# A change to a kernel

A Trainium2 kernel in Tile for eight cores. Each change is traced through the code before it is run; then its result is given, and at the end why.

## The inputs

From the reference program:

~~~python
kernel_name = 'mk_perceiver_d1_seqx_r2_d97167'
~~~

The reference program's inputs, by name, type and shape, before any split over the cores:

~~~text
x: bfloat16 [2, 512, 512]
ctx_1024: bfloat16 [2, 8192, 512]
L0_xattn_hW: bfloat16 [512, 512]
L0_xattn_hb: bfloat16 [512]
L0_xattn_cW: bfloat16 [512, 512]
L0_xattn_cb: bfloat16 [512]
L0_xattn_qW: bfloat16 [512, 512]
L0_xattn_qb: bfloat16 [512]
L0_xattn_kW: bfloat16 [512, 512]
L0_xattn_kb: bfloat16 [512]
L0_xattn_vW: bfloat16 [512, 512]
L0_xattn_vb: bfloat16 [512]
L0_xattn_oW: bfloat16 [512, 512]
L0_xattn_ob: bfloat16 [512]
L0_attn_A_log: bfloat16 [512, 16]
L0_attn_B_param: bfloat16 [512, 16]
L0_attn_C_param: bfloat16 [512, 16]
L0_attn_log_dt: bfloat16 [512]
L0_attn_in_w: bfloat16 [1024, 512]
L0_attn_in_b: bfloat16 [1024]
L0_attn_out_w: bfloat16 [512, 512]
L0_attn_out_b: bfloat16 [512]
L0_attn_ln_g: bfloat16 [512]
L0_attn_ln_b: bfloat16 [512]
L0_ffn_gate_w: bfloat16 [512, 8]
L0_ffn_gate_b: bfloat16 [8]
L0_ffn_expert_w: bfloat16 [8, 512, 512]
L0_ffn_expert_b: bfloat16 [8, 512]
~~~

## The kernel

This version passes the check below. Parts that the changes do not touch are left out, as marked.

~~~python
import math
import numpy as np
import ml_dtypes
from concourse import mybir, bass
from concourse.libnrt import PhysicalAddress, get_dma_mask_from_physical, logical_to_physical_core_id
from concourse.kernels.custom_comms.operand import DstId, remote_transfer
Pool = mybir.EngineType.Pool
BF = mybir.dt.bfloat16
F32 = mybir.dt.float32
U32 = mybir.dt.uint32
ACT = mybir.ActivationFunctionType
OP = mybir.AluOpType
AX = mybir.AxisListType
SCALE = 1.0 / math.sqrt(512.0)
EPS = 1e-5
NPBF = ml_dtypes.bfloat16
def input_shard_spec():
    tok = ("core_b", "hbm")
    every = ("core_a", "core_b", "hbm")
    return {
        "x": ("core_a", tok, None),
        "ctx_1024": ("core_a", tok, None),
        "L0_xattn_oW": (every, None),
        "L0_attn_in_w": (every, None),
        "L0_attn_out_w": (every, None),
        "L0_attn_A_log": (tok, None),
        "L0_attn_B_param": (tok, None),
        "L0_attn_C_param": (tok, None),
        "L0_attn_log_dt": (tok,),
    }
def _phys(arm, r):
    lg = arm.logical - arm.logical % 8 + r
    return logical_to_physical_core_id(lg % 128, arm.node_id_4, trn_type="TRN2")
def _lanes(arm, peers, per):
    ps = arm.pa.phys
    free = {r: get_dma_mask_from_physical(ps, _phys(arm, r)) for r in peers}
    taken, got = 0, {}
    for r in sorted(peers, key=lambda r: (bin(free[r]).count("1"), r)):
        m = [e for e in range(16) if (free[r] & ~taken) >> e & 1][:per]
        assert len(m) == per
        got[r] = sum(1 << e for e in m)
        taken |= got[r]
    return got
def _send(cc, arm, moves, per, sem):
    lanes = _lanes(arm, list(moves), per)
    out = []
    for r, (src, dst) in moves.items():
        pa = PhysicalAddress.from_phys(_phys(arm, r), node_id=arm.node_id_4)
        out.append(remote_transfer(
            dst_ids=[DstId(rid=pa.rid, pnc=pa.pnc)], dma_engine_mask=lanes[r],
            remote_sem=sem.sem, src=src, dst=dst))
    cc.remote_dma_fused(out)
# ... lines 53 to 65 left out
def kernel(tc, ins, outs):
    nc = tc.nc
    I = lambda n: ins[n]
    X = lambda n: ins["L0_xattn_" + n]
    S = lambda n: ins["L0_attn_" + n]
    Mo = lambda n: ins["L0_ffn_" + n]
    out = outs[0]
    V, A, G, PE, SP = nc.vector, nc.scalar, nc.gpsimd, nc.tensor, nc.sync
    SPE = mybir.EngineType.SP
# ... lines 75 to 83 left out
    with tc.sbuf_pool(name="sb", bufs=1) as sb, \
# ... lines 85 to 91 left out
        def t(shape, dt, name, tag=None):
            return sb.tile(shape, dt, name=name, tag=tag or name)
        def bank(pool, shape, dt, name, tag):
            return pool.tile(shape, dt, name=name, tag=tag)
        def after(dma, ins_name):
            tc.add_manual_dep(dma.ins, ins_name, mybir.DependencyInfo(
                mybir.DependencyClass.Sync, mybir.DependencyReason.DATA))
            return dma
        x_sb = t([128, 512], BF, "x_sb")
        idb = t([128, 128], BF, "idb")
        hq = t([128, 2, 4, 512], BF, "hq", "A8")
        kc = t([128, 2, 4, 512], BF, "kc", "B8")
        ctxN = t([128, 16, 512], BF, "ctxN")
        bv = t([8, 128], BF, "bv")
        bv2 = t([20, 128], BF, "bv2")
        cst = t([128, 276], F32, "cst_sb")
        idf = cst[:, 148:276]
        ssm = t([16, 3, 128], BF, "ssm")
        ldt = t([16, 8], BF, "ldt")
        def wload(eng, src, dst):
            return eng.dma_start(out=dst, in_=src.rearrange("(c p) i -> p c i", p=128))
        def bload(eng, src, lo, n):
            b = bv[lo:lo + n, :] if lo < 8 else bv2[lo - 8:lo - 8 + n, :]
            eng.dma_start(out=b, in_=src.rearrange("(c p) -> c p", p=128))
        SP.dma_start(out=x_sb[:], in_=I("x")[0])
        A.dma_start(out=idb[:], in_=idb_d[:, :])
        hview = X("hW").rearrange("(c p) i -> p c i", p=128)
        SP.dma_start(out=hq[:, 0, 0:2], in_=hview[:, 0:2])
        SP.dma_start(out=hq[:, 0, 2:4], in_=hview[:, 2:4])
        wload(SP, X("qW"), hq[:, 1])
        bload(A, X("hb"), 0, 4)
        bload(A, X("qb"), 4, 4)
        A.preload_act_table_set("natural_log_exp_and_others")
        wload(SP, X("kW"), kc[:, 0])
        wload(SP, X("cW"), kc[:, 1])
        cview = I("ctx_1024")[0].rearrange("(p k) d -> p k d", k=16)
        for c in range(4):
            SP.dma_start(out=ctxN[:, 4 * c:4 * c + 4, :], in_=cview[:, 4 * c:4 * c + 4, :])
        G.dma_start(out=ldt[:], in_=S("log_dt").rearrange("(g c) -> g c", g=16))
        for k, nme in enumerate(("A_log", "B_param", "C_param")):
            G.dma_start(out=ssm[:, k, :], in_=S(nme).rearrange("(g c) n -> g (c n)", g=16))
        bload(G, X("vb"), 8, 4)
        bload(G, S("ln_g"), 12, 4)
        bload(G, S("ln_b"), 16, 4)
        bload(G, S("in_b"), 20, 8)
        G.dma_start(out=cst[:], in_=cst_d[:, :])
        hW, qW, kW, cW = hq[:, 0], hq[:, 1], kc[:, 0], kc[:, 1]
        qg = t([128, 4, 4, 128], BF, "qg")
        wg = t([128, 8, 1280], BF, "wg")
        orx = t([128, 3, 516], mybir.dt.uint16, "orx")
        urx = t([128, 4, 128], BF, "urx")
        yrx = t([128, 4, 128], BF, "yrx")
        frx = [t([128, 8, 256], BF, "frx0"), t([128, 8, 256], BF, "frx1")]
        epsc = t([128, 2], F32, "epsc")
        V.memset(epsc[:, 0:1], EPS)
        V.memset(epsc[:, 1:2], EPS * EPS)
        zero = t([128, 512], BF, "zero", "sh9")
        V.memset(zero[:], 0.0)
        pz = bank(psA, [128, 512], F32, "ps_warm", "a")
        for _ in range(7):
            PE.matmul(pz[:], zero[:, 0:128], zero[:], start=True, stop=True)
        with tc.collective(replica_groups=[list(range(8))],
                           shared_outs=[qg[:], wg[:], orx[:], urx[:], yrx[:], frx[0][:], frx[1][:]], sems=7) as cc:
            sQ, sW, sO, sU, sY, sF, sG = cc.sems
            def stats(src, name):
                st = wk.tile([128, 6], F32, name=name + "_st", tag="st")
                V.bn_stats(st[:], src)
                mv = t([128, 2], F32, name + "_mv")
                V.bn_aggr(mv[:], st[:])
                return mv
            def stats2(src, name):
                st = wk.tile([128, 2, 6], F32, name=name + "_st", tag="st2")
                for h in range(2):
                    V.bn_stats(st[:, h], src[:, 256 * h:256 * h + 256])
                mv = t([128, 2], F32, name + "_mv")
                V.bn_aggr(mv[:], st[:])
                return mv
            def rsqrt(var, mul, add, name):
                a = wk.tile([128, 1], F32, name=name + "_a", tag="rsq")
                A.activation(a[:], var, ACT.Ln, scale=mul, bias=epsc[:, add:add + 1])
                r = t([128, 1], F32, name)
                A.activation(r[:], a[:], ACT.Exp, scale=-0.5)
                return r
            def center(dst, src, mv, r):
                return V.tensor_scalar(dst, src, mv[:, 0:1], r[:], OP.subtract, OP.mult)
            def transp(src_of, n, ident, name, width=128, pool="t"):
                ps = bank({"t": psT, "s": psS, "a": psA}[pool], [128, n, width], BF, name, pool)
                for k in range(n):
                    PE.transpose(ps[:, k, :], src_of(k), ident)
                return ps
# ... lines 182 to 191 left out
            v3 = lambda ap: ap.rearrange("g (c n) -> g c n", c=8)
            def ssm_a():
                dtb = dt[:].unsqueeze(2).to_broadcast([16, 8, 16])
                A.activation(dt[:], ldt[:], ACT.Exp)
                A.activation(lc[:, 0, :], ssm[:, 0, :], ACT.Exp)
                G.tensor_scalar(dt[:], dt[:], 1e-4, 1.0, OP.max, OP.min)
                G.tensor_tensor(v3(lc[:, 0, :]), v3(lc[:, 0, :]), dtb, OP.mult)
                G.tensor_scalar(lc[:, 0, :], lc[:, 0, :], -1.0, math.log(1e-8), OP.mult, OP.max)
                G.tensor_scalar(lc[:, 0, :], lc[:, 0, :], -1e-8, None, OP.min)
                G.tensor_tensor(lc[:, 1, :], ssm[:, 2, :], ssm[:, 1, :], OP.mult)
                G.tensor_tensor(v3(lc[:, 1, :]), v3(lc[:, 1, :]), dtb, OP.mult)
            lam8 = lambda h, n: lct[:, 0, 8 * h:8 * h + 8].unsqueeze(2).to_broadcast([128, 8, n])
            j8 = cst[:, 0:128].unsqueeze(1).to_broadcast([128, 8, 128])
            def ssm_a2():
                ps = bank(psT, [128, 2, 16], F32, "ps_lc", "t")
                for k in range(2):
                    PE.transpose(ps[:, k, :], lc[:, k, :], idf[:16, :16])
                A.copy(lct[:], ps[:])
            def ssm_b():
                lam = lct[:, 0, :]
                for h in range(2):
                    G.tensor_tensor(e1[:, 8 * h:8 * h + 8], j8, lam8(h, 128), OP.mult)
                G.tensor_tensor(e2[:], cst[:, 128:132].unsqueeze(1).to_broadcast([128, 16, 4]),
                                lam.unsqueeze(2).to_broadcast([128, 16, 4]), OP.mult)
            def ssm_b2():
                A.activation(e2[:], e2[:], ACT.Exp)
                G.tensor_tensor(e2[:], e2[:], lct[:, 1, :].unsqueeze(2).to_broadcast([128, 16, 4]), OP.mult)
                for c in range(8):
                    G.tensor_scalar(bd[:, :, c, :], e2[:], cst[:, 132 + c:133 + c], None, OP.mult)
                bdf = bd[:].rearrange("p g c i -> p g (c i)")
                G.tensor_copy(bdb[:, 0], bdf)
                G.tensor_tensor(bdb[:, 1], bdf, bdb[:, 0], OP.subtract)
            def ssm_c(h):
                A.activation(e1b[:, 8 * h:8 * h + 8], e1[:, 8 * h:8 * h + 8], ACT.Exp)
# ... lines 226 to 230 left out
            def wT(w, r, name, ks):
                for c in ks:
                    ps = transp(lambda k: w[:, c, 128 * k:128 * k + 128], 4, idb[:], name + "_ps", pool="s")
                    (V.tensor_copy if c % 2 else A.copy)(r[:, :, 128 * c:128 * c + 128], ps[:])
            def lin(lhs_of, rhs, name, pool="a"):
                r = [bank({"t": psT, "a": psA}[pool], [128, 2, 128], F32, name, pool) for _ in range(2)]
                for f, ks in ((0, (0, 1)), (2, (0, 1)), (0, (2, 3)), (1, range(4)), (2, (2, 3)), (3, range(4))):
                    for k in ks:
                        PE.matmul(r[f // 2][:, f % 2, :], lhs_of(k, f), rhs[:, k, :], start=(k == 0), stop=(k == 3))
                return r
            def evac(dst, ps, bias=None):
                for h in range(2):
                    if bias is None:
                        r = V.tensor_copy(dst[:, 2 * h:2 * h + 2], ps[h][:])
                    else:
                        r = V.tensor_tensor(dst[:, 2 * h:2 * h + 2], ps[h][:],
                                            bias[:, 2 * h:2 * h + 2].unsqueeze(2).to_broadcast([128, 2, 128]), OP.add)
                return r
            hWT = t([128, 4, 512], BF, "hWT", "b0")
            qWT = t([128, 4, 512], BF, "qWT", "b1")
            wT(hW, hWT, "hWT", range(2))
            ps = transp(lambda k: xn[:, 128 * k:128 * k + 128], 4, idb[:], "ps_xnT")
            xnT = t([128, 4, 128], BF, "xnT", "sh1")
            V.tensor_copy(xnT[:], ps[:])
            wT(hW, hWT, "hWT", range(2, 4))
            psb = bank(psT, [128, 8], BF, "ps_bv", "t")
            PE.transpose(psb[:], bv[0:8, :], idb[:8, :8])
            bcol = t([128, 28], F32, "bcol")
            V.tensor_copy(bcol[:, 0:8], psb[:])
            ps = lin(lambda k, f: hWT[:, k, 128 * f:128 * f + 128], xnT, "ps_h")
            hT = t([128, 4, 128], BF, "hT", "sh2")
            evac(hT, ps, bcol[:, 0:4])
            wT(qW, qWT, "qWT", range(4))
            ps = lin(lambda k, f: qWT[:, k, 128 * f:128 * f + 128], hT, "ps_q", "t")
            qT32 = t([128, 4, 128], F32, "qT32", "f2k")
            qT = t([128, 4, 128], BF, "qT", "sh3")
            evac(qT, ps, bcol[:, 4:8])
            for f in range(4):
                A.activation(qT32[:, f], ps[f // 2][:, f % 2], ACT.Identity, bias=bcol[:, 4 + f:5 + f])
            ssm_a()
            ps = lin(lambda k, f: kW[:, k, 128 * f:128 * f + 128], qT, "ps_t")
            tT = t([128, 4, 128], BF, "tT", "sh4")
            evac(tT, ps)
            ps = lin(lambda k, f: cW[:, k, 128 * f:128 * f + 128], tT, "ps_qp", "t")
            qpT = t([128, 4, 128], BF, "qpT")
            qp_done = evac(qpT, ps).ins.name
            def peer(me, d):
                return me - me % 4 + ((me % 4) ^ d)
            for arm in tc.SwitchCoreId([Pool], n=512):
                me = arm.logical % 8
                _send(cc, arm, {peer(me, d): (qpT[:], qg[:, d]) for d in (1, 2, 3)}, 4, sQ)
            cc.wait_inc(sQ, 12, acquire=[qg[:]])
            vW = t([128, 2, 4, 512], BF, "vW_sb", "k8")[:, 0]
            oWs = t([64, 512], BF, "oWs", "sh6")
            inWs = t([128, 512], BF, "inWs", "f2kb")
            outWs = t([64, 512], BF, "outWs", "sh8")
            after(SP.dma_start(out=oWs[:], in_=X("oW")[:, :]), qp_done)
            SP.dma_start(out=inWs[:], in_=S("in_w")[:, :])
            SP.dma_start(out=outWs[:], in_=S("out_w")[:, :])
            wload(SP, X("vW"), vW)
            def rowload(src, n, name):
                b = t([128, n], BF, name)
                SP.dma_start(out=b[:], in_=src.partition_broadcast(128))
                return b
            cb_bc = rowload(X("cb")[:], 512, "cb_bc")
            ob_bc = rowload(X("ob")[:], 512, "ob_bc")
            inbr = t([1, 512], BF, "inbr")
            SP.dma_start(out=inbr[:], in_=S("in_b")[0:512].unsqueeze(0))
            ones1 = t([1, 128], BF, "ones1")
            G.memset(ones1[:], 1.0)
            outb_bc = rowload(S("out_b")[:], 512, "outb_bc")
            gb_bc = rowload(Mo("gate_b")[:], 8, "gb_bc")
            def ssm_k():
                ps = bank(psS, [128, 16, 32], F32, "ps_k", "s")
                for g in range(16):
                    for h in range(2):
                        PE.matmul(ps[:, g, :], e1b[:, g, :], bdb[:, h, g, :], start=(h == 0), stop=(h == 1))
                kv = ps[:].rearrange("p g (c i) -> p i g c", i=4)
                for i in range(4):
                    A.copy(kt_sb[:, i, :].rearrange("p (g c) -> p g c", c=8), kv[:, i])
            def dft(src, h, name, pool="a"):
                ps = bank({"t": psT, "a": psA}[pool], [128, 2, 2, 128], F32, name, pool)
                for ri in range(2):
                    for f in range(2):
                        lo = 512 * ri + 256 * h + 128 * f
                        for i in range(4):
                            PE.matmul(ps[:, ri, f, :], fwd[:, i, lo:lo + 128], src[:, i, :], start=(i == 0), stop=(i == 3))
                return ps
            def ssm_f(h, kk, ps):
                A.copy(kk[:, h, 0], ps[:])
                A.copy(kk[:, h, 1, 0], ps[:, 1])
                A.copy(kk[:, h, 1, 1], ps[:, 0])
                if h == 0:
                    A.mul(kk[0:1, 0, 0, 1, 0, :], ps[0:1, 1, 0, :], 0.0)
                    A.mul(kk[0:1, 0, 1, 0, 0, :], ps[0:1, 1, 0, :], 0.0)
                    A.copy(kk[0:1, 0, 1, 1, 0, :], ps[0:1, 1, 0, :])
            gw_b = t([128, 4, 8], BF, "gw_b")
            SP.dma_start(out=gw_b[:], in_=Mo("gate_w").rearrange("(c p) e -> p c e", p=128))
            eb = t([8, 512], BF, "eb")
            SP.dma_start(out=eb[:], in_=Mo("expert_b")[:, :])
            ew = t([128, 8, 4, 512], BF, "ew")
            def eload(lo, hi, dep=None):
                for e in range(lo, hi):
                    d_ = SP.dma_start(out=ew[:, e], in_=Mo("expert_w")[e].rearrange("(c p) o -> p c o", p=128))
                    if dep:
                        after(d_, dep)
            eload(0, 1)
            ctxT = t([128, 4, 2048], BF, "ctxT")
            qsrc = lambda d: qpT[:] if d == 0 else qg[:, d]
            st = {}
            def ctx_k(kt, pool, eng):
                ps = transp(lambda d: ctxN[:, kt, 128 * d:128 * d + 128], 4, idb[:], "ps_ctxT", pool=pool)
                eng(ctxT[:, :, 128 * kt:128 * kt + 128], ps[:])
            def begin(d):
                st[d] = dict(mx=wk.tile([128, 4], F32, name=f"mx{d}", tag="mx"), sc=[],
                             o=t([128, 516 if d else 4], mybir.dt.uint16, f"o_sb{d}"))
            def score(d, c, pool="s"):
                ps = bank({"s": psS, "a": psA}[pool], [128, 512], F32, f"ps_s{d}", pool)
                for k in range(4):
                    PE.matmul(ps[:], qsrc(d)[:, k, :], ctxT[:, k, 512 * c:512 * c + 512], start=(k == 0), stop=(k == 3))
                st[d]["sm"] = V.tensor_reduce(st[d]["mx"][:, c:c + 1], ps[:], AX.X, OP.max).ins.name
                st[d]["sc"].append(ps)
            def soft(d):
                s = st[d]
                s["ml"] = ml = s["o"][:, -4:].bitcast(F32)
                nm = wk.tile([128, 1], F32, name=f"nm{d}", tag="nm")
                V.tensor_reduce(nm[:], s["mx"][:], AX.X, OP.max)
                s["nm"] = V.tensor_scalar(nm[:], nm[:], -SCALE, None, OP.mult).ins.name
                V.tensor_scalar(ml[:, 0:1], nm[:], -1.0, None, OP.mult)
                s["ls"] = wk.tile([128, 4], F32, name=f"ls{d}", tag="ls")
                s["p"] = t([128, 2048], BF, f"p_sb{d}", f"b{d % 2}")
                for c in range(4):
                    A.activation(s["p"][:, 512 * c:512 * c + 512], s["sc"][c][:], ACT.Exp, bias=nm[:], scale=SCALE,
                                 accum_out=s["ls"][:, c:c + 1])
            def ptrans(d):
                s = st[d]
                s["pt"] = t([128, 16, 128], BF, f"pt{d}", ("A8", "b4", "b5", "b4")[d])
                for h in range(2):
                    ps = bank(psT, [128, 8, 128], BF, "ps_pt", "t")
                    for k in range(8):
                        kk_ = 8 * h + k
                        PE.transpose(ps[:, k, :], s["p"][:, 128 * kk_:128 * kk_ + 128], idb[:])
                    (V.tensor_copy if h else A.copy)(s["pt"][:, 8 * h:8 * h + 8, :], ps[:])
                V.tensor_reduce(s["ml"][:, 1:2], s["ls"][:], AX.X, OP.add)
            def pv(d, ks=range(16)):
                s = st[d]
                if 0 in ks:
                    s["po"] = bank(psA, [128, 512], F32, "ps_o", "a")
                for k in ks:
                    PE.matmul(s["po"][:], s["pt"][:, k, :], ctxN[:, k, :], start=(k == 0), stop=(k == 15))
            def osend(d):
                s = st[d]
                s["oc"] = V.tensor_copy(s["o"][:, 0:512].bitcast(BF), s["po"][:]).ins.name
                for arm in tc.SwitchCoreId([Pool], n=512):
                    me = arm.logical % 8
                    _send(cc, arm, {peer(me, d): (s["o"][:], orx[:, d - 1])}, 8, sO)
            def warm(n):
                pz = bank(psA, [128, 512], F32, "ps_warm", "a")
                for _ in range(n):
                    PE.matmul(pz[:], idb[:], ctxN[:, 0, :], start=True, stop=True)
            ws = t([128, 1280], BF, "ws")
            g1 = t([128, 4, 64], BF, "g1", "sh7")
            id64 = idb[:64, :64]
            def wprep_o():
                ps = transp(lambda k: oWs[:, 128 * k:128 * k + 128], 4, id64, "ps_ow", width=64, pool="a")
                A.copy(ws[:, 768:1024], flat(ps[:]))
            def wprep_a():
                ps = transp(lambda k: inWs[:, 128 * k:128 * k + 128], 4, idb[:], "ps_inw")
                V.tensor_copy(ws[:, 0:512], flat(ps[:]))
                ps = transp(lambda k: outWs[:, 128 * k:128 * k + 128], 4, id64, "ps_outw", width=64)
                V.tensor_copy(ws[:, 512:768], flat(ps[:]))
            def wprep_b():
                oT = ws[:, 768:1024].rearrange("p (c f) -> p c f", c=4)
                ps = bank(psA, [128, 4, 64], F32, "ps_g1", "a")
                for c in range(4):
                    for f in range(4):
                        PE.matmul(ps[:, c, :], vW[:, f, 128 * c:128 * c + 128], oT[:, f, :], start=(f == 0), stop=(f == 3))
                V.tensor_copy(g1[:], ps[:])
            def wprep_c():
                ps = bank(psA, [128, 4, 64], F32, "ps_g2", "a")
                for d in range(4):
                    for c in range(4):
                        PE.matmul(ps[:, d, :], cW[:, c, 128 * d:128 * d + 128], g1[:, c, :], start=(c == 0), stop=(c == 3))
                w_done = V.tensor_copy(ws[:, 1024:1280], flat(ps[:])).ins.name
                cc.remote_dma_broadcast_einops(wg[:], ws[:], remote_sem=sW, repeat="R p f -> S p R f")
                return w_done
            uWT = lambda k, h: wg[:, 2 * h:2 * h + 2, 128 * k:128 * k + 128]
            zWT = lambda k, c: wg[:, 4 + c, 128 * k:128 * k + 128]
            outWT = lambda k: wg[:, :, 512 + 64 * k:512 + 64 * k + 64]
            oWT = lambda k: wg[:, :, 768 + 64 * k:768 + 64 * k + 64]
            voWT = lambda k: wg[:, :, 1024 + 64 * k:1024 + 64 * k + 64]
            vcb = t([128, 4], F32, "vcb")
            qvT = t([128, 4, 128], BF, "qvT", "sh5")
            xob = t([128, 512], F32, "xob")
            def qv_a():
                j = t([128, 4, 512], F32, "vcb_terms", "d8")
                for f in range(4):
                    G.tensor_tensor(j[:, f], vW[:, f, :], cb_bc[:], OP.mult)
                return j
            def qv_b(j):
                for f in range(4):
                    A.activation(j[:, f], j[:, f], ACT.Copy, accum_out=vcb[:, f:f + 1])
                G.tensor_tensor(vcb[:], vcb[:], bcol[:, 8:12], OP.add)
                G.tensor_tensor(qvT[:], qT32[:], bc4(vcb[:]), OP.add)
            ve = {0: A.copy, 1: V.tensor_copy}
            for kt in range(8):
                ctx_k(kt, "s", ve[kt % 2])
            begin(0)
            score(0, 0)
            for kt in range(8, 12):
                ctx_k(kt, "ta"[kt % 2], ve[kt % 2])
            score(0, 1)
            for kt in range(12, 16):
                ctx_k(kt, "ta"[kt % 2], ve[kt % 2])
            score(0, 2)
            ssm_a2()
            ssm_b()
            score(0, 3)
            wprep_o()
            soft(0)
            wprep_a()
            wprep_b()
            psb = bank(psT, [128, 20], BF, "ps_bv2", "t")
            PE.transpose(psb[:], bv2[:], idb[:20, :20])
            V.tensor_copy(bcol[:, 8:28], psb[:])
            begin(1)
            for c in range(4):
                score(1, c, "s" if c else "a")
            soft(1)
            ptrans(0)
            w_done = wprep_c()
            ssm_b2()
            begin(2)
            fwd = t([128, 4, 1024], BF, "fwd", "B8")
# ... lines 465 to 469 left out
            soft(2)
            eload(1, 4, st[2]["nm"])
            ssm_c(0)
            ssm_c(1)
# ... lines 474 to 477 left out
            for c in range(3):
                score(3, c)
            eload(4, 8, st[3]["sm"])
            ptrans(2)
            score(3, 3)
            pv(2, range(12))
            soft(3)
            ptrans(3)
            pv(2, range(12, 16))
            osend(2)
            pv(3)
            qv_b(vterms)
            osend(3)
            after(SP.dma_start(out=fwd[:], in_=fwd_d[:, :, :]), st[3]["oc"])
            cc.wait_inc(sW, 16, acquire=[wg[:]])
            pq = bank(psA, [128, 512], F32, "ps_qv", "a")
            for k in range(4):
                PE.matmul(pq[:], qvT[:, k, :], oWT(k), start=(k == 0), stop=False)
            xobq = xob
            cc.wait_inc(sO, 24, acquire=[orx[:]])
            s0 = st[0]
            po = [None] * 4
            oT0 = t([128, 4, 128], BF, "oT0", "sh2")
            def pvT(d):
                po[d] = bank(psS, [128, 128], F32, "ps_oT0", "s")
                for k in range(16):
                    PE.matmul(po[d][:], ctxN[:, k, 128 * d:128 * d + 128], s0["pt"][:, k, :], start=(k == 0), stop=(k == 15))
            def pvT_out(d):
                A.copy(oT0[:, d, :], po[d][:])
# ... lines 507 to 532 left out
            V.tensor_copy(oTm[:], ps[:])
            pw = bank(psT, [128, 512], F32, "ps_x1", "t")
            for k in range(4):
                PE.matmul(pw[:], oT0[:, k, :], voWT(k), start=(k == 0), stop=(k == 3))
            for k in range(4):
                PE.matmul(pq[:], oTm[:, k, :], voWT(k), start=False, stop=(k == 3))
            V.scalar_tensor_tensor(xobq[:], pw[:], wgt[:, 0:1], xobq[:], OP.mult, OP.add)
            x1 = t([128, 512], F32, "x1", "f2k")
            hs = [slice(0, 256), slice(256, 512)]
            for c in hs:
                V.tensor_tensor(x1[:, c], pq[:, c], xobq[:, c], OP.add)
            late = t([128, 4, 512], F32, "late", "d8")
            ssm_k()
            mv1 = stats2(x1, "ln1")
            s12 = rsqrt(mv1[:, 1:2], 1.0 + EPS, 1, "s12")
            kk = t([128, 2, 2, 2, 2, 128], F32, "kk", "k8")
            kf = [dft(kt_sb, 0, "ps_kf0")]
            n1 = t([128, 512], BF, "n1", "sh0")
            n1T = t([128, 4, 128], BF, "n1T", "sh1")
            for c in hs:
                center(n1[:, c], x1[:, c], mv1, s12)
            pn = [transp(lambda k: n1[:, 256 * h + 128 * k:256 * h + 128 * k + 128], 2, idb[:], "ps_n1") for h in range(2)]
            for k in (0, 2, 1, 3):
                g_, b_ = bcol[:, 12 + k:13 + k], bcol[:, 16 + k:17 + k]
                if k < 2:
                    V.tensor_scalar(n1T[:, k, :], pn[0][:, k, :], g_, b_, OP.mult, OP.add)
                else:
                    A.activation(n1T[:, k, :], pn[1][:, k - 2, :], ACT.Identity, scale=g_, bias=b_)
            s1 = rsqrt(mv1[:, 1:2], 1.0, 0, "s1")
            u = t([128, 4, 128], BF, "u", "sh4")
            pu = [bank(psS, [128, 2, 128], F32, "ps_u", "s") for h in range(2)]
            for h in range(2):
                PE.matmul(flat(pu[h][:]), ones1[:], inbr[:, 256 * h:256 * h + 256], start=True, stop=False)
            for k in range(4):
                for h in range(2):
                    PE.matmul(pu[h][:], n1T[:, k, :], uWT(k, h), start=False, stop=(k == 3))
            V.tensor_copy(u[:, 0:2], pu[0][:])
            A.copy(u[:, 2:4], pu[1][:])
            for arm in tc.SwitchCoreId([Pool], n=512):
                me = arm.logical % 8
                g = me - me % 4
                _send(cc, arm, {r: (u[:, r % 4, :], urx[:, me % 4]) for r in range(g, g + 4)}, 4, sU)
            cc.wait_inc(sU, 16, acquire=[urx[:]])
            psz = bank(psS, [128, 4, 128], F32, "ps_z", "s")
            for c in range(4):
                for k in range(4):
                    PE.matmul(psz[:, c, :], zWT(k, c), n1T[:, k, :], start=(k == 0), stop=(k == 3))
            kf.append(dft(kt_sb, 1, "ps_kf1", "t"))
            for h in range(2):
                ssm_f(h, kk, kf[h])
            z = late[:, 1].rearrange("p (c f) -> p c f", c=4)
            V.tensor_tensor(z, psz[:], bc4(bcol[:, 24:28]), OP.add)
            sg = late[:, 2].rearrange("p (c f) -> p c f", c=4)
            V.tensor_scalar(sg, z, -43.0, None, OP.max)
            r = late[:, 3]
            center(r[:], x1[:], mv1, s1)
            A.activation(sg, sg, ACT.Exp, scale=-1.0)
            A.activation(sg, sg, ACT.Ln, bias=1.0)
            A.activation(sg, sg, ACT.Exp, scale=-1.0)
            rb = t([128, 2, 512], BF, "rb")
            G.tensor_tensor(r[:], r[:], outb_bc[:], OP.add)
            G.tensor_copy(rb[:, 0], r[:])
            G.tensor_tensor(rb[:, 1], r[:], rb[:, 0], OP.subtract)
            zs = t([128, 4, 128], BF, "zs", "sh6")
            G.tensor_tensor(zs[:], z, sg, OP.mult)
            yf = t([128, 2, 2, 2, 128], BF, "yf", "e2k")
            psy = [bank(psS, [128, 2, 128], F32, "ps_y", "s") for h in range(2)]
            uf = [dft(urx, h, f"ps_uf{h}") for h in range(2)]
            pp = [[wk.tile([128, 2, 2, 128], BF, name=f"pp{i}{h}", tag=f"junk{i}") for h in range(2)] for i in range(2)]
            def prod(h, i):
                V.tensor_tensor(pp[i][h][:], uf[h][:], kk[:, h, i], OP.mult)
            def comb(h, i):
                V.tensor_tensor(yf[:, h, i], pp[i][h][:, 0], pp[i][h][:, 1], (OP.subtract, OP.add)[i])
                for q in range(2):
                    for f in range(2):
                        PE.matmul(flat(psy[q][:]), yf[:, h, i, f, :], inv[:, 4 * i + 2 * h + f, 256 * q:256 * q + 256],
                                  start=(h + i + f == 0), stop=(h + i + f == 3))
# ... lines 610 to 620 left out
            for arm in tc.SwitchCoreId([Pool], n=512):
                me = arm.logical % 8
                g = me - me % 4
                _send(cc, arm, {r_: (y[:, r_ % 4, :], yrx[:, me % 4]) for r_ in range(g, g + 4)}, 4, sY)
            cc.wait_inc(sY, 16, acquire=[yrx[:]])
            py = [bank(psS, [128, 256], F32, "ps_y2", "s") for h in range(2)]
            for h in range(2):
# ... lines 628 to 631 left out
            for h in range(2):
                V.tensor_tensor(yz[:, 2 * h:2 * h + 2], yrx[:, 2 * h:2 * h + 2], zs[:, 2 * h:2 * h + 2], OP.mult)
            for h in range(2):
                for k in range(4):
                    PE.matmul(py[h][:].rearrange("p (s f) -> p s f", s=4), yz[:, k, :], outWT(k)[:, 4 * h:4 * h + 4], start=False, stop=(k == 3))
            warm(9)
            x2 = late[:, 0]
            sm = t([128, 4], F32, "ln2_sum")
            for h in range(2):
                V.tensor_scalar(x2[:, hs[h]], py[h][:], 10.0, -10.0, OP.min, OP.max)
            for h in range(2):
                V.scalar_tensor_tensor(x2[:, hs[h]], x2[:, hs[h]], 1.0, x1[:, hs[h]], OP.mult, OP.add, accum_out=sm[:, h:h + 1])
            V.tensor_scalar(sm[:, 2:3], sm[:, 0:1], sm[:, 1:2], -1.0 / 512, OP.add, OP.mult)
            nh = t([128, 2, 512], BF, "nh", "d8b")
            for c in hs:
                V.tensor_scalar(nh[:, 0, c], x2[:, c], sm[:, 2:3], None, OP.add)
            sq = late[:, 3]
            A.activation(sq, x2, ACT.Square, bias=sm[:, 2:3], accum_out=sm[:, 3:4])
            lnv = t([128, 1], F32, "ln2_log")
            A.activation(lnv[:], sm[:, 3:4], ACT.Ln, scale=1.0 / 512, bias=epsc[:, 0:1])
            r2 = t([128, 1], F32, "r2")
            A.activation(r2[:], lnv[:], ACT.Exp, scale=-0.5)
            sd = t([128, 1], F32, "sd2")
            A.activation(sd[:], lnv[:], ACT.Exp, scale=0.5)
            n2b = t([128, 2, 4, 128], BF, "n2b", "n2b")
            for h in range(2):
                p_ = bank(psT, [128, 2, 128], BF, "ps_n2", "t")
                for k in range(2):
                    PE.transpose(p_[:, k, :], nh[:, 0, 256 * h + 128 * k:256 * h + 128 * k + 128], idb[:])
                V.tensor_copy(n2b[:, 0, 2 * h:2 * h + 2], p_[:])
            V.scalar_tensor_tensor(nh[:, 1], x2, sm[:, 2:3], nh[:, 0], OP.add, OP.subtract)
            fin = t([128, 512], BF, "fin", "sh9")
            px = {}
            def expert(e, ks=range(4)):
                if 0 in ks:
                    px[e] = bank(psS, [128, 512], F32, "ps_e", "s")
                for k in ks:
                    PE.matmul(px[e][:], n2b[:, 0, k, :], ew[:, e, k, :], start=(k == 0), stop=(k == 3))
            expert(0)
            p_ = transp(lambda k: nh[:, 1, 128 * k:128 * k + 128], 4, idb[:], "ps_n2l")
# ... lines 672 to 691 left out
            def acc(e, h):
                c = hs[h]
                V.scalar_tensor_tensor(x2[:, c], px[e][:, c], ohr[:, e:e + 1], x2[:, c], OP.mult, OP.add)
# ... lines 695 to 722 left out
            def finish(h):
                c = ho[h]
                V.scalar_tensor_tensor(fin[:, c], pf[h][:], r2[:], x2[:, c], OP.mult, OP.add)
            def ship(h, sem):
                for arm in tc.SwitchCoreId([Pool, SPE, mybir.EngineType.Activation], n=512):
                    me = arm.logical % 8
                    if me:
                        _send(cc, arm, {0: (fin[:, ho[h]], frx[h][:, me])}, 8, sem)
                    else:
                        cc.wait_inc(sem, 56, acquire=[frx[h][:]])
                        SP.dma_start(out=out[0, 0:128, ho[h]], in_=fin[:, ho[h]])
                        A.dma_start(out=out[0, 128:512, ho[h]].rearrange("(r p) f -> p r f", p=128), in_=frx[h][:, 1:4])
                        SP.dma_start(out=out[1, :, ho[h]].rearrange("(r p) f -> p r f", p=128), in_=frx[h][:, 4:8])
# ... lines 736 to 740 left out
~~~

## The check

Each version is built for the chip and then run in the instruction-level simulator with its race detector on. The run must end, and the outputs must be finite and agree with the reference within bounds. A version can fail by a data race, a semaphore race, a deadlock, NaN or inf, wrong values, a read of memory that it has not written, or a refusal by the build. The simulator fills memory that was never written with NaN and refuses most reads of bytes that still belong to an earlier tile. Tile gives a tile its slot at its first write; tiles of one tag take their slots in the order in which the code first writes them, while other ready work may be reordered; a deadlock over slots is found when the kernel is built. The race detector takes semaphore waits and drains, with what follows from them, as order. Queue order serves between TensorE's matmuls and transposes, except in the row-tile case below; on another engine it does not order a compute instruction's write after an earlier compute instruction's read, whatever the distance. It also counts as data races, when nothing orders them, two engines on one PSUM bank and 32-partition quadrant, reads included; two matmuls from different row tiles of one tiling mode into one bank and quadrant; and two Pool instructions in which different Q7 cores both read or both write the same 16 partitions, the cores being counted from each operand's start partition. A wait on an engine's compute instruction covers its earlier compute instructions. Most reads of SBUF or PSUM bytes last written under another tensor's name are refused, padding included.

## Change 1, to the kernel above

~~~diff
--- before.py
+++ after.py
@@ -22,6 +22,7 @@
         "ctx_1024": ("core_a", tok, None),
         "L0_xattn_oW": (every, None),
         "L0_attn_in_w": (every, None),
+        "L0_attn_in_b": (every,),
         "L0_attn_out_w": (every, None),
         "L0_attn_A_log": (tok, None),
         "L0_attn_B_param": (tok, None),
@@ -103,7 +104,7 @@
         kc = t([128, 2, 4, 512], BF, "kc", "B8")
         ctxN = t([128, 16, 512], BF, "ctxN")
         bv = t([8, 128], BF, "bv")
-        bv2 = t([20, 128], BF, "bv2")
+        bv2 = t([13, 128], BF, "bv2")
         cst = t([128, 276], F32, "cst_sb")
         idf = cst[:, 148:276]
         ssm = t([16, 3, 128], BF, "ssm")
@@ -122,10 +123,11 @@
         bload(A, X("hb"), 0, 4)
         bload(A, X("qb"), 4, 4)
         A.preload_act_table_set("natural_log_exp_and_others")
+        cview = I("ctx_1024")[0].rearrange("(p k) d -> p k d", k=16)
+        SP.dma_start(out=ctxN[:, 0:4, :], in_=cview[:, 0:4, :])
         wload(SP, X("kW"), kc[:, 0])
         wload(SP, X("cW"), kc[:, 1])
-        cview = I("ctx_1024")[0].rearrange("(p k) d -> p k d", k=16)
-        for c in range(4):
+        for c in range(1, 4):
             SP.dma_start(out=ctxN[:, 4 * c:4 * c + 4, :], in_=cview[:, 4 * c:4 * c + 4, :])
         G.dma_start(out=ldt[:], in_=S("log_dt").rearrange("(g c) -> g c", g=16))
         for k, nme in enumerate(("A_log", "B_param", "C_param")):
@@ -133,18 +135,20 @@
         bload(G, X("vb"), 8, 4)
         bload(G, S("ln_g"), 12, 4)
         bload(G, S("ln_b"), 16, 4)
-        bload(G, S("in_b"), 20, 8)
+        bload(G, S("in_b"), 20, 1)
         G.dma_start(out=cst[:], in_=cst_d[:, :])
         hW, qW, kW, cW = hq[:, 0], hq[:, 1], kc[:, 0], kc[:, 1]
         qg = t([128, 4, 4, 128], BF, "qg")
-        wg = t([128, 8, 1280], BF, "wg")
+        wg = t([128, 8, 1282], BF, "wg")
         orx = t([128, 3, 516], mybir.dt.uint16, "orx")
         urx = t([128, 4, 128], BF, "urx")
         yrx = t([128, 4, 128], BF, "yrx")
         frx = [t([128, 8, 256], BF, "frx0"), t([128, 8, 256], BF, "frx1")]
-        epsc = t([128, 2], F32, "epsc")
+        epsc = t([128, 4], F32, "epsc")
         V.memset(epsc[:, 0:1], EPS)
-        V.memset(epsc[:, 1:2], EPS * EPS)
+        V.memset(epsc[:, 1:2], EPS - EPS * EPS / (1.0 + EPS))
+        V.memset(epsc[:, 2:3], -0.5 * math.log1p(EPS))
+        V.memset(epsc[:, 3:4], 10.0)
         zero = t([128, 512], BF, "zero", "sh9")
         V.memset(zero[:], 0.0)
         pz = bank(psA, [128, 512], F32, "ps_warm", "a")
@@ -246,6 +250,10 @@
                         r = V.tensor_tensor(dst[:, 2 * h:2 * h + 2], ps[h][:],
                                             bias[:, 2 * h:2 * h + 2].unsqueeze(2).to_broadcast([128, 2, 128]), OP.add)
                 return r
+            ctxT = t([128, 4, 2048], BF, "ctxT")
+            def ctx_k(kt, pool, eng):
+                ps = transp(lambda d: ctxN[:, kt, 128 * d:128 * d + 128], 4, idb[:], "ps_ctxT", pool=pool)
+                eng(ctxT[:, :, 128 * kt:128 * kt + 128], ps[:])
             hWT = t([128, 4, 512], BF, "hWT", "b0")
             qWT = t([128, 4, 512], BF, "qWT", "b1")
             wT(hW, hWT, "hWT", range(2))
@@ -255,22 +263,26 @@
             wT(hW, hWT, "hWT", range(2, 4))
             psb = bank(psT, [128, 8], BF, "ps_bv", "t")
             PE.transpose(psb[:], bv[0:8, :], idb[:8, :8])
-            bcol = t([128, 28], F32, "bcol")
+            bcol = t([128, 21], F32, "bcol")
+            lnb = t([128, 4], BF, "lnb")
             V.tensor_copy(bcol[:, 0:8], psb[:])
             ps = lin(lambda k, f: hWT[:, k, 128 * f:128 * f + 128], xnT, "ps_h")
             hT = t([128, 4, 128], BF, "hT", "sh2")
             evac(hT, ps, bcol[:, 0:4])
             wT(qW, qWT, "qWT", range(4))
+            ctx_k(0, "s", A.copy)
             ps = lin(lambda k, f: qWT[:, k, 128 * f:128 * f + 128], hT, "ps_q", "t")
             qT32 = t([128, 4, 128], F32, "qT32", "f2k")
             qT = t([128, 4, 128], BF, "qT", "sh3")
             evac(qT, ps, bcol[:, 4:8])
             for f in range(4):
                 A.activation(qT32[:, f], ps[f // 2][:, f % 2], ACT.Identity, bias=bcol[:, 4 + f:5 + f])
-            ssm_a()
+            ctx_k(1, "s", A.copy)
             ps = lin(lambda k, f: kW[:, k, 128 * f:128 * f + 128], qT, "ps_t")
             tT = t([128, 4, 128], BF, "tT", "sh4")
             evac(tT, ps)
+            ctx_k(2, "s", A.copy)
+            ssm_a()
             ps = lin(lambda k, f: cW[:, k, 128 * f:128 * f + 128], tT, "ps_qp", "t")
             qpT = t([128, 4, 128], BF, "qpT")
             qp_done = evac(qpT, ps).ins.name
@@ -294,10 +306,8 @@
                 return b
             cb_bc = rowload(X("cb")[:], 512, "cb_bc")
             ob_bc = rowload(X("ob")[:], 512, "ob_bc")
-            inbr = t([1, 512], BF, "inbr")
-            SP.dma_start(out=inbr[:], in_=S("in_b")[0:512].unsqueeze(0))
-            ones1 = t([1, 128], BF, "ones1")
-            G.memset(ones1[:], 1.0)
+            ones = t([128, 128], BF, "ones")
+            G.memset(ones[:], 1.0)
             outb_bc = rowload(S("out_b")[:], 512, "outb_bc")
             gb_bc = rowload(Mo("gate_b")[:], 8, "gb_bc")
             def ssm_k():
@@ -335,12 +345,8 @@
                     if dep:
                         after(d_, dep)
             eload(0, 1)
-            ctxT = t([128, 4, 2048], BF, "ctxT")
             qsrc = lambda d: qpT[:] if d == 0 else qg[:, d]
             st = {}
-            def ctx_k(kt, pool, eng):
-                ps = transp(lambda d: ctxN[:, kt, 128 * d:128 * d + 128], 4, idb[:], "ps_ctxT", pool=pool)
-                eng(ctxT[:, :, 128 * kt:128 * kt + 128], ps[:])
             def begin(d):
                 st[d] = dict(mx=wk.tile([128, 4], F32, name=f"mx{d}", tag="mx"), sc=[],
                              o=t([128, 516 if d else 4], mybir.dt.uint16, f"o_sb{d}"))
@@ -388,7 +394,8 @@
                 pz = bank(psA, [128, 512], F32, "ps_warm", "a")
                 for _ in range(n):
                     PE.matmul(pz[:], idb[:], ctxN[:, 0, :], start=True, stop=True)
-            ws = t([128, 1280], BF, "ws")
+            ws = t([128, 1282], BF, "ws")
+            wraw = t([128, 4, 128], BF, "wraw", "sh3")
             g1 = t([128, 4, 64], BF, "g1", "sh7")
             id64 = idb[:64, :64]
             def wprep_o():
@@ -396,7 +403,8 @@
                 A.copy(ws[:, 768:1024], flat(ps[:]))
             def wprep_a():
                 ps = transp(lambda k: inWs[:, 128 * k:128 * k + 128], 4, idb[:], "ps_inw")
-                V.tensor_copy(ws[:, 0:512], flat(ps[:]))
+                A.copy(wraw[:], ps[:])
+                V.tensor_tensor(ws[:, 0:512].rearrange("p (c f) -> p c f", c=4), ps[:], bc4(bcol[:, 12:16]), OP.mult)
                 ps = transp(lambda k: outWs[:, 128 * k:128 * k + 128], 4, id64, "ps_outw", width=64)
                 V.tensor_copy(ws[:, 512:768], flat(ps[:]))
             def wprep_b():
@@ -406,14 +414,20 @@
                     for f in range(4):
                         PE.matmul(ps[:, c, :], vW[:, f, 128 * c:128 * c + 128], oT[:, f, :], start=(f == 0), stop=(f == 3))
                 V.tensor_copy(g1[:], ps[:])
+                ps = bank(psT, [128, 1], F32, "ps_wb", "t")
+                for k in range(4):
+                    PE.matmul(ps[:], wraw[:, k, :], lnb[:, k:k + 1], start=(k == 0), stop=(k == 3))
+                wb = t([128, 1], F32, "wb")
+                V.tensor_tensor(wb[:], ps[:], bcol[:, 20:21], OP.add)
+                V.tensor_copy(ws[:, 1280:1281], wb[:])
+                V.tensor_tensor(ws[:, 1281:1282], wb[:], ws[:, 1280:1281], OP.subtract)
             def wprep_c():
                 ps = bank(psA, [128, 4, 64], F32, "ps_g2", "a")
                 for d in range(4):
                     for c in range(4):
                         PE.matmul(ps[:, d, :], cW[:, c, 128 * d:128 * d + 128], g1[:, c, :], start=(c == 0), stop=(c == 3))
-                w_done = V.tensor_copy(ws[:, 1024:1280], flat(ps[:])).ins.name
+                V.tensor_copy(ws[:, 1024:1280], flat(ps[:]))
                 cc.remote_dma_broadcast_einops(wg[:], ws[:], remote_sem=sW, repeat="R p f -> S p R f")
-                return w_done
             uWT = lambda k, h: wg[:, 2 * h:2 * h + 2, 128 * k:128 * k + 128]
             zWT = lambda k, c: wg[:, 4 + c, 128 * k:128 * k + 128]
             outWT = lambda k: wg[:, :, 512 + 64 * k:512 + 64 * k + 64]
@@ -433,7 +447,7 @@
                 G.tensor_tensor(vcb[:], vcb[:], bcol[:, 8:12], OP.add)
                 G.tensor_tensor(qvT[:], qT32[:], bc4(vcb[:]), OP.add)
             ve = {0: A.copy, 1: V.tensor_copy}
-            for kt in range(8):
+            for kt in range(3, 8):
                 ctx_k(kt, "s", ve[kt % 2])
             begin(0)
             score(0, 0)
@@ -443,6 +457,10 @@
             for kt in range(12, 16):
                 ctx_k(kt, "ta"[kt % 2], ve[kt % 2])
             score(0, 2)
+            psb = bank(psT, [128, 13], BF, "ps_bv2", "t")
+            PE.transpose(psb[:], bv2[:], idb[:13, :13])
+            A.copy(bcol[:, 8:21], psb[:])
+            A.copy(lnb[:], psb[:, 8:12])
             ssm_a2()
             ssm_b()
             score(0, 3)
@@ -450,15 +468,12 @@
             soft(0)
             wprep_a()
             wprep_b()
-            psb = bank(psT, [128, 20], BF, "ps_bv2", "t")
-            PE.transpose(psb[:], bv2[:], idb[:20, :20])
-            V.tensor_copy(bcol[:, 8:28], psb[:])
             begin(1)
             for c in range(4):
                 score(1, c, "s" if c else "a")
             soft(1)
             ptrans(0)
-            w_done = wprep_c()
+            wprep_c()
             ssm_b2()
             begin(2)
             fwd = t([128, 4, 1024], BF, "fwd", "B8")
@@ -485,11 +500,17 @@
             ptrans(3)
             pv(2, range(12, 16))
             osend(2)
+            cc.wait_inc(sW, 16, acquire=[wg[:]])
+            dgu = t([128, 4, 2, 128], BF, "dgu", "e2k")
+            for r in range(4):
+                V.tensor_tensor(dgu[:, r], idb[:].unsqueeze(1).to_broadcast([128, 2, 128]),
+                                wg[:, r, 1280:1282].unsqueeze(2).to_broadcast([128, 2, 128]), OP.mult)
+            zb = t([128, 4], F32, "zb")
+            V.tensor_tensor(zb[:].unsqueeze(2), wg[:, 4:8, 1280:1281], wg[:, 4:8, 1281:1282], OP.add)
             pv(3)
             qv_b(vterms)
             osend(3)
             after(SP.dma_start(out=fwd[:], in_=fwd_d[:, :, :]), st[3]["oc"])
-            cc.wait_inc(sW, 16, acquire=[wg[:]])
             pq = bank(psA, [128, 512], F32, "ps_qv", "a")
             for k in range(4):
                 PE.matmul(pq[:], qvT[:, k, :], oWT(k), start=(k == 0), stop=False)
@@ -539,35 +560,41 @@
             V.scalar_tensor_tensor(xobq[:], pw[:], wgt[:, 0:1], xobq[:], OP.mult, OP.add)
             x1 = t([128, 512], F32, "x1", "f2k")
             hs = [slice(0, 256), slice(256, 512)]
-            for c in hs:
-                V.tensor_tensor(x1[:, c], pq[:, c], xobq[:, c], OP.add)
             late = t([128, 4, 512], F32, "late", "d8")
+            ls = t([128, 8], F32, "ln1_s")
+            for h in range(2):
+                V.scalar_tensor_tensor(x1[:, hs[h]], pq[:, hs[h]], 1.0, xobq[:, hs[h]], OP.mult, OP.add, accum_out=ls[:, h:h + 1])
+                A.activation(late[:, 1, hs[h]], x1[:, hs[h]], ACT.Square, accum_out=ls[:, 2 + h:3 + h])
             ssm_k()
-            mv1 = stats2(x1, "ln1")
-            s12 = rsqrt(mv1[:, 1:2], 1.0 + EPS, 1, "s12")
-            kk = t([128, 2, 2, 2, 2, 128], F32, "kk", "k8")
-            kf = [dft(kt_sb, 0, "ps_kf0")]
+            ub = t([128, 512], F32, "ub")
+            pb = bank(psS, [128, 512], F32, "ps_ub", "s")
+            for r in range(4):
+                for i in range(2):
+                    PE.matmul(pb[:, 128 * r:128 * r + 128], ones[:], dgu[:, r, i], start=(i == 0), stop=(i == 1))
+            nm = ls[:, 4:5]
+            V.tensor_scalar(nm, ls[:, 0:1], ls[:, 1:2], -1.0 / 512, OP.add, OP.mult)
             n1 = t([128, 512], BF, "n1", "sh0")
             n1T = t([128, 4, 128], BF, "n1T", "sh1")
             for c in hs:
-                center(n1[:, c], x1[:, c], mv1, s12)
+                V.tensor_scalar(n1[:, c], x1[:, c], nm, None, OP.add)
+            e2c = EPS * EPS / (1.0 + EPS)
+            V.tensor_scalar(ls[:, 5:6], ls[:, 0:1], ls[:, 1:2], 1.0 / 512, OP.add, OP.mult)
+            V.tensor_scalar(ls[:, 6:7], ls[:, 2:3], 1.0 / 512, e2c, OP.mult, OP.add)
+            V.scalar_tensor_tensor(ls[:, 6:7], nm, ls[:, 5:6], ls[:, 6:7], OP.mult, OP.add)
+            s12 = t([128, 1], F32, "s12")
+            A.activation(ls[:, 7:8], ls[:, 3:4], ACT.Ln, scale=1.0 / 512, bias=ls[:, 6:7])
+            A.activation(s12[:], ls[:, 7:8], ACT.Exp, scale=-0.5, bias=epsc[:, 2:3])
             pn = [transp(lambda k: n1[:, 256 * h + 128 * k:256 * h + 128 * k + 128], 2, idb[:], "ps_n1") for h in range(2)]
-            for k in (0, 2, 1, 3):
-                g_, b_ = bcol[:, 12 + k:13 + k], bcol[:, 16 + k:17 + k]
-                if k < 2:
-                    V.tensor_scalar(n1T[:, k, :], pn[0][:, k, :], g_, b_, OP.mult, OP.add)
-                else:
-                    A.activation(n1T[:, k, :], pn[1][:, k - 2, :], ACT.Identity, scale=g_, bias=b_)
-            s1 = rsqrt(mv1[:, 1:2], 1.0, 0, "s1")
+            V.tensor_copy(n1T[:, 0:2], pn[0][:])
+            A.copy(n1T[:, 2:4], pn[1][:])
+            A.copy(ub[:], pb[:])
             u = t([128, 4, 128], BF, "u", "sh4")
             pu = [bank(psS, [128, 2, 128], F32, "ps_u", "s") for h in range(2)]
             for h in range(2):
-                PE.matmul(flat(pu[h][:]), ones1[:], inbr[:, 256 * h:256 * h + 256], start=True, stop=False)
-            for k in range(4):
-                for h in range(2):
-                    PE.matmul(pu[h][:], n1T[:, k, :], uWT(k, h), start=False, stop=(k == 3))
-            V.tensor_copy(u[:, 0:2], pu[0][:])
-            A.copy(u[:, 2:4], pu[1][:])
+                for k in range(4):
+                    PE.matmul(pu[h][:], n1T[:, k, :], uWT(k, h), start=(k == 0), stop=(k == 3))
+                V.scalar_tensor_tensor(u[:, 2 * h:2 * h + 2].rearrange("p c f -> p (c f)"), flat(pu[h][:]), s12[:], ub[:, hs[h]], OP.mult, OP.add)
+            kk = t([128, 2, 2, 2, 2, 128], F32, "kk", "k8")
             for arm in tc.SwitchCoreId([Pool], n=512):
                 me = arm.logical % 8
                 g = me - me % 4
@@ -577,15 +604,30 @@
             for c in range(4):
                 for k in range(4):
                     PE.matmul(psz[:, c, :], zWT(k, c), n1T[:, k, :], start=(k == 0), stop=(k == 3))
-            kf.append(dft(kt_sb, 1, "ps_kf1", "t"))
-            for h in range(2):
-                ssm_f(h, kk, kf[h])
+            dgs = t([128, 2, 128], BF, "dgs")
+            V.tensor_scalar(dgs[:, 0], idb[:], s12[:], None, OP.mult)
+            V.scalar_tensor_tensor(dgs[:, 1], idb[:], s12[:], dgs[:, 0], OP.mult, OP.subtract)
+            p12 = bank(psT, [128, 128], F32, "ps_s12", "t")
+            for i in range(2):
+                PE.matmul(p12[:], ones[:], dgs[:, i], start=(i == 0), stop=(i == 1))
+            s12b = t([128, 128], F32, "s12b")
+            A.copy(s12b[:], p12[:])
+            kf = [dft(kt_sb, 0, "ps_kf0"), dft(kt_sb, 1, "ps_kf1", "t")]
             z = late[:, 1].rearrange("p (c f) -> p c f", c=4)
-            V.tensor_tensor(z, psz[:], bc4(bcol[:, 24:28]), OP.add)
+            V.tensor_tensor(z, psz[:], s12b[:].unsqueeze(1).to_broadcast([128, 4, 128]), OP.mult)
+            V.tensor_tensor(z, z, bc4(zb[:]), OP.add)
             sg = late[:, 2].rearrange("p (c f) -> p c f", c=4)
             V.tensor_scalar(sg, z, -43.0, None, OP.max)
+            var = t([128, 1], F32, "ln1_var")
+            V.tensor_scalar(var[:], ls[:, 3:4], 1.0 / 512, ls[:, 6:7], OP.mult, OP.add)
+            s1 = t([128, 1], F32, "s1")
+            A.activation(var[:], var[:], ACT.Ln, bias=epsc[:, 1:2])
+            A.activation(s1[:], var[:], ACT.Exp, scale=-0.5)
+            for h in range(2):
+                ssm_f(h, kk, kf[h])
             r = late[:, 3]
-            center(r[:], x1[:], mv1, s1)
+            V.tensor_scalar(r[:], x1[:], nm, s1[:], OP.add, OP.mult)
+            G.tensor_scalar(x1[:], x1[:], -10.0, None, OP.add)
             A.activation(sg, sg, ACT.Exp, scale=-1.0)
             A.activation(sg, sg, ACT.Ln, bias=1.0)
             A.activation(sg, sg, ACT.Exp, scale=-1.0)
@@ -638,13 +680,18 @@
             x2 = late[:, 0]
             sm = t([128, 4], F32, "ln2_sum")
             for h in range(2):
-                V.tensor_scalar(x2[:, hs[h]], py[h][:], 10.0, -10.0, OP.min, OP.max)
-            for h in range(2):
-                V.scalar_tensor_tensor(x2[:, hs[h]], x2[:, hs[h]], 1.0, x1[:, hs[h]], OP.mult, OP.add, accum_out=sm[:, h:h + 1])
+                A.activation(x2[:, hs[h]], py[h][:], ACT.Relu, bias=epsc[:, 3:4])
+                V.scalar_tensor_tensor(x2[:, hs[h]], x2[:, hs[h]], 20.0, x1[:, hs[h]], OP.min, OP.add, accum_out=sm[:, h:h + 1])
             V.tensor_scalar(sm[:, 2:3], sm[:, 0:1], sm[:, 1:2], -1.0 / 512, OP.add, OP.mult)
             nh = t([128, 2, 512], BF, "nh", "d8b")
-            for c in hs:
-                V.tensor_scalar(nh[:, 0, c], x2[:, c], sm[:, 2:3], None, OP.add)
+            V.tensor_scalar(nh[:, 0, hs[0]], x2[:, hs[0]], sm[:, 2:3], None, OP.add)
+            A.activation(nh[:, 0, hs[1]], x2[:, hs[1]], ACT.Identity, bias=sm[:, 2:3])
+            n2b = t([128, 2, 4, 128], BF, "n2b", "n2b")
+            for h in range(2):
+                p_ = bank(psT, [128, 2, 128], BF, "ps_n2", "t")
+                for k in range(2):
+                    PE.transpose(p_[:, k, :], nh[:, 0, 256 * h + 128 * k:256 * h + 128 * k + 128], idb[:])
+                (V.tensor_copy, A.copy)[h](n2b[:, 0, 2 * h:2 * h + 2], p_[:])
             sq = late[:, 3]
             A.activation(sq, x2, ACT.Square, bias=sm[:, 2:3], accum_out=sm[:, 3:4])
             lnv = t([128, 1], F32, "ln2_log")
@@ -653,12 +700,6 @@
             A.activation(r2[:], lnv[:], ACT.Exp, scale=-0.5)
             sd = t([128, 1], F32, "sd2")
             A.activation(sd[:], lnv[:], ACT.Exp, scale=0.5)
-            n2b = t([128, 2, 4, 128], BF, "n2b", "n2b")
-            for h in range(2):
-                p_ = bank(psT, [128, 2, 128], BF, "ps_n2", "t")
-                for k in range(2):
-                    PE.transpose(p_[:, k, :], nh[:, 0, 256 * h + 128 * k:256 * h + 128 * k + 128], idb[:])
-                V.tensor_copy(n2b[:, 0, 2 * h:2 * h + 2], p_[:])
             V.scalar_tensor_tensor(nh[:, 1], x2, sm[:, 2:3], nh[:, 0], OP.add, OP.subtract)
             fin = t([128, 512], BF, "fin", "sh9")
             px = {}
~~~

### Trace

1. The diff in order.
- Spec: `L0_attn_in_b` is sharded over `every`. `bv2` shrinks to 13 rows.
- Loads: `cview` and the first `ctxN` chunk move ahead of `kW`. `in_b` loads one row.
- `wg` and `ws` grow to 1282 columns, `epsc` to 4.
- `ctxT` and `ctx_k` are defined earlier, and chunks 0 to 2 are transposed among the q projections (psS). `ssm_a` moves.
- `bcol` goes to 21 columns; `lnb` is new.
- `inbr` and `ones1` go; `ones` comes.
- `wprep_a` and `wprep_b` fold gain and bias into `ws`, using `wraw` (tag sh3) and `wb`. `w_done` goes.
- The `bv2` transpose moves before `ssm_a2`.
- The sW wait moves before `pv(3)`. `dgu` (tag e2k) and `zb` are new.
- The LN1 statistics, `u`, `z`, `s1`, the clamp and the order of the LN2 transposes are rewritten.

2. Small loads. `bload(G, S("in_b"), 20, 1)` takes `bv2[12:13]`, and the source must be 128 values. `in_w` is sharded the same way and gives the [128, 512] tile `inWs`, so 1024 values over eight cores give 128. Rows: vb 0–3, ln_g 4–7, ln_b 8–11, in_b 12; all 13 are written. `bcol[:, 8:21]` then holds vb in 8–11, ln_g in 12–15, ln_b in 16–19, in_b in 20. `lnb` takes `psb[:, 8:12]`, which is ln_b.

3. Does the odd width of 13 in `PE.transpose(psb[:], bv2[:], idb[:13, :13])` do harm? The Trainium skill's PSUM page says a 2-byte transpose writes pairs, and an odd count zeroes the half-word after the last element. All 13 elements start at an aligned word and land at their own addresses; the fourteenth slot lies in the tile's padded bank, and both `A.copy` reads stop by 13. Whether the builder dislikes an odd count is not shown; the data is right.

4. Are `bcol` 12–15 written before `wprep_a` uses them? The copy now stands before `ssm_a2`, and `wprep_a` follows `soft(0)`. The multiply has one PSUM input (`ps`) and one SBUF input, which is legal. vb in `bcol[:, 8:12]` is used only in `qv_b`, later.

5. `ctx_k(0..2)` read `ctxN[:, 0..2]`, inside the moved chunk `0:4`. The later loop starts at 3, so chunks 0 to 15 are each written once. Their psS banks are released by `A.copy` with no dependency on later work.

6. `wraw` shares sh3 with `qT`. The last printed read of `qT` is the `ps_t` product; `qv_b` reads `qT32`. So the slot frees before `wprep_a`. In `wprep_b`, `wraw[:, k, :]` is [128, 128] stationary and `lnb[:, k:k+1]` moving, giving W·ln_b as [128, 1]. `wb` adds in_b; columns 1280 and 1281 hold its high and low bf16 parts.

7. Is every byte of `ws` written before the broadcast? 0–511 and 512–767 in `wprep_a`, 768–1023 in `wprep_o`, 1280 and 1281 in `wprep_b`, 1024–1279 in `wprep_c`. Complete; `wg` has the matching width.

8. Can the earlier `cc.wait_inc(sW, 16, ...)` hang cores against each other? Each core's broadcast stands in `wprep_c`, before `osend(2)`, and needs nothing from sO. No core's sW send waits on a peer's `osend(3)`. The count is unchanged and `wg` is acquired before `dgu` and `zb` read it.

9. `dgu[:, r, i]` is the identity times column 1280+i of core r. For r=0, 1, 3 the matmul with `ones` broadcasts core r's 128 biases into `pb[:, 128r:128r+128]`. Each pair starts at i=0 and ends at i=1; the next start clears written-bits but not finished data. r 0–3 match `uWT`; `zb` takes 4–7, matching `zWT`.

10. Is tag e2k free when `dgu` is written? `yf` (also 2048 bytes) comes after `pb` has read `dgu`. An earlier holder stands in left-out lines: `bd` and `bdb` would both be 2048 bytes by their indexing. `bd` is finished after `ssm_b2`. `bdb` is read in `ssm_k`, later, and would make `dgu` wait ahead of other VectorE work. The lines that name the tags are not printed, so this stays open.

11. LN1 numbers. `ls` 0, 1 are sums; 2, 3 are squares; nm is minus the mean. Column 6 is sq0/512 + e2c − mean². The Ln adds sq1/512, so it takes var + ε²/(1+ε). The Exp bias of −0.5·log1p(ε) restores the factor 1+ε, so `s12` matches the old value. For `s1`, `epsc[:, 1]` adds ε − e2c, giving var + ε. Every column is written before it is read, accumulators being F32.

12. `u`: tokens lie on partitions in `pu`, so `s12` as a per-partition scalar is right, and `ub` is added unscaled. `z`: tokens lie on the free axis, so `s12b[:, tok]` built from the `dgs` diagonals (high plus low) is right, then `zb` per feature. `z` and the Square output share `late[:, 1]`, and Tile orders them.

13. PSUM slots. psS: `ps_k`, `pb`, `pu0`, `pu1`, `psz`, each with a printed evacuation that does not need the next bank. psT: `pn` twice, `p12`, `kf1`; `pn` is freed by the `n1T` copies, `p12` by `s12b`. `pn[0]` and `pn[1]` are separate tiles, hence banks, so VectorE and ScalarE do not collide. psA: `kf0` is freed by `ssm_f` before `uf`.

14. The clamp. `G.tensor_scalar(x1[:], x1[:], -10.0, ...)` stands after `r`, Square and `n1` have read `x1`; Tile inserts those waits. Then relu(py+10), min 20, plus x1−10 equals clip(py, ±10)+x1. GpSimd touches SBUF only. `epsc[:, 3]` is memset.

15. LN2: `nh` halves go to two engines in separate columns; `n2b` halves come from separate `p_` tiles and are written before `expert(0)`. No operand is illegal.

16. Removed names `w_done`, `inbr`, `ones1`, `mv1` have no remaining printed reader; left-out lines may not be guessed at. `rsqrt` with `add=1` from an unseen call would change only by about 1e-5.

17. Weighing: algebra, shapes, writers and waits all close. The riskiest new access is `dgu` under e2k, of which the printed part closes with `yf` after `pb`; its earlier holder is unseen. The odd transpose is second. The extra bf16 rounding of W·gain replaces the rounding after the gain and should stay in bounds. The forecast is a pass.

Verdict before the run: it passes the check (chance of passing: 75 in 100).

### Result

The version passed the check.

## Why change 1 passed

A near version produced NaN or inf:

~~~text
concourse.bass_interp.WorkerFailure: Worker process crashed during simulation: 4 (exit code 1)
Worker 4 raised bass_rust.NonfiniteError: ws_904 has 1 nan elements, 0.000609399375975039%
~~~

From that version to this one:

~~~diff
--- before.py
+++ after.py
@@ -418,5 +418,8 @@
                 for k in range(4):
                     PE.matmul(ps[:], wraw[:, k, :], lnb[:, k:k + 1], start=(k == 0), stop=(k == 3))
-                V.tensor_tensor(ws[:, 1280:1282].bitcast(F32), ps[:], bcol[:, 20:21], OP.add)
+                wb = t([128, 1], F32, "wb")
+                V.tensor_tensor(wb[:], ps[:], bcol[:, 20:21], OP.add)
+                V.tensor_copy(ws[:, 1280:1281], wb[:])
+                V.tensor_tensor(ws[:, 1281:1282], wb[:], ws[:, 1280:1281], OP.subtract)
             def wprep_c():
                 ps = bank(psA, [128, 4, 64], F32, "ps_g2", "a")
@@ -499,11 +502,10 @@
             osend(2)
             cc.wait_inc(sW, 16, acquire=[wg[:]])
-            wbias = lambda r: wg[:, r, 1280:1282].bitcast(F32)
             dgu = t([128, 4, 2, 128], BF, "dgu", "e2k")
             for r in range(4):
-                V.tensor_scalar(dgu[:, r, 0], idb[:], wbias(r), None, OP.mult)
-                V.scalar_tensor_tensor(dgu[:, r, 1], idb[:], wbias(r), dgu[:, r, 0], OP.mult, OP.subtract)
+                V.tensor_tensor(dgu[:, r], idb[:].unsqueeze(1).to_broadcast([128, 2, 128]),
+                                wg[:, r, 1280:1282].unsqueeze(2).to_broadcast([128, 2, 128]), OP.mult)
             zb = t([128, 4], F32, "zb")
-            V.tensor_copy(zb[:].unsqueeze(2), wg[:, 4:8, 1280:1282].bitcast(F32))
+            V.tensor_tensor(zb[:].unsqueeze(2), wg[:, 4:8, 1280:1281], wg[:, 4:8, 1281:1282], OP.add)
             pv(3)
             qv_b(vterms)
~~~

The riskiest spot is how the folded bias `wb` crosses cores inside the bf16 tile `ws`. `V.tensor_copy(ws[:, 1280:1281], wb[:])` stores its bf16 high part. The next line stores the bf16 remainder with `OP.subtract`. Both columns are ordinary finite bf16 numbers, and `ones` times `dgu`, like `zb`, adds them back.

The near version wrote one fp32 value across both columns through `.bitcast(F32)`. Its readers reassembled the fp32, so the values themselves were sound. But `ws` is a bf16 tile. Half of each value is raw low mantissa bits, and as bf16 these are NaN when bits 14 to 7 are all ones and any of the low seven is set: 127 of 256 × 128 exponent-mantissa patterns, about 1 in 258. With 128 partitions per core, a hit on some core is to be expected.

The message fits: 128 × 1282 = 164096 elements, and 1/164096 is 0.000609 %, one element of the whole `ws`. Likely the check fired when the broadcast read `ws[:]`; the message does not name the instruction. That the bits of `ws` were tested for finiteness as bf16 here is read from that percentage, which counts 2-byte elements. A push that copies bits would probably be unharmed on the chip: not run.

The trace in hindsight. Step 9 slips: it names r=0, 1 and 3, where the loop over `range(4)` covers r=2 as well. Step 3 is loose: only the run of 13 starts on an aligned word, and every second element lies in the other half of a word. Neither changes the verdict, and no other false step was found. Steps 6 and 7 come nearest to the cause: columns 1280 and 1281 hold "high and low bf16 parts", and every column of `ws` is written before the broadcast. Neither asks whether each stored bf16 is finite, which is what the near version broke. Step 9 closes the reassembly in `pb`.

Step 10 rests on left-out lines for `bd` and `bdb`; the pass shows that the build found no slot deadlock on e2k. Step 3 left open whether an odd transpose width is accepted; it was, here. Step 13 is argued without the pool depths, which are not printed.

To carry over. When a change packs fp32 bits into a bf16 tile through a bitcast, check whether the simulator tests that tile as bf16, since raw low halves can read as NaN; a high part plus a remainder stays finite.
